# Splitting the first W1 block load in two, reordering the start-up transposes and the first high/low split, and merging the b0 semaphores

A Trainium2 kernel in raw Bass, reviewed for correctness before it was run.

## The reference

~~~python
import numpy as np
import jax
import jax.numpy as jnp
def _softmax(x, axis=-1):
    return jax.nn.softmax(x, axis=axis)
def _gelu(x):
    return jax.nn.gelu(x, approximate=True)
def _silu(x):
    return jax.nn.silu(x)
def _sigmoid(x):
    return jax.nn.sigmoid(x)
def _layernorm(x, axis=-1, eps=1e-05):
    m = jnp.mean(x, axis=axis, keepdims=True)
    v = jnp.var(x, axis=axis, keepdims=True)
    return (x - m) / jnp.sqrt(v + eps)
def _scatter_add(tgt, idx, src, axis=0):
    return tgt.at[idx].add(src)
def _segment_sum(src, seg, n):
    return jax.ops.segment_sum(src, seg, n)
kernel_name = 'mk_cond_resid_d2_seqx_r4_ffe75e'
def setup_inputs(seed: int=0):
    np.random.seed(seed)
    _w = jnp.asarray
    def _rec_inputs():
        import jax
        import jax.numpy as jnp
        _rk = jax.random.key(seed)
        x = -0.000125 + 0.9999 * jax.random.normal(jax.random.fold_in(_rk, 1), (8, 256, 1024), jnp.float32)
        _lenS = 256 - jax.random.randint(jax.random.fold_in(_rk, 7), (8,), 0, max(1, 256 // 4) + 1, jnp.int32)
        _lenS2 = 256 - jax.random.randint(jax.random.fold_in(_rk, 8), (8,), 0, max(1, 256 // 4) + 1, jnp.int32)
        itok_B_0_2 = jax.random.randint(jax.random.fold_in(_rk, 11), (8,), 0, 3, jnp.int32)
        itok_B_0_23 = jax.random.randint(jax.random.fold_in(_rk, 12), (8,), 0, 24, jnp.int32)
        return (x, itok_B_0_2, itok_B_0_23)
    x, itok_B_0_2, itok_B_0_23 = _rec_inputs()
    def _L0_cond_setup():
        import jax, jax.numpy as jnp
        import numpy as np
        B, S, D_IN, D_OUT = (4, 512, 1024, 1024)
        R, NUM_LABELERS = (32, 5)
        LORA_SCALING = 16 / 32
        key = jax.random.key(seed)
        k1, k2, k3, k4, k5 = jax.random.split(key, 5)
        x = jax.random.normal(k1, (B, S, D_IN), dtype=jnp.float32)
        labeler_index = jax.random.randint(k2, (B,), 0, NUM_LABELERS, dtype=jnp.int64)
        W = jax.random.normal(k3, (D_OUT, D_IN), dtype=jnp.float32) * 0.02
        lora_A = jax.random.normal(k4, (NUM_LABELERS, D_IN, R), dtype=jnp.float32) * 0.02
        lora_B_w = jax.random.normal(k5, (D_OUT, R), dtype=jnp.float32) * 0.02
        return {'x': x, 'labeler_index': labeler_index, 'W': W, 'lora_A': lora_A, 'lora_B_w': lora_B_w}
    _L0_cond_all = _L0_cond_setup()
    _L0_cond_in = {k: v for k, v in _L0_cond_all.items() if k in ('W', 'lora_A', 'lora_B_w')}
    del _L0_cond_all
    def _L1_cond_setup():
        import jax, jax.numpy as jnp
        import numpy as np
        R = 16
        ALPHA = 32
        SCALING = ALPHA / R
        SLOTS = 32
        IN_F = 1024
        OUT_F = 1024
        B, T = (8, 256)
        key = jax.random.key(seed)
        k1, k2, k3, k4, k5, k6 = jax.random.split(key, 6)
        x = jax.random.normal(k1, (B, T, IN_F), dtype=jnp.float32)
        adapter_mapping = jax.random.randint(k2, (B,), 0, SLOTS, dtype=jnp.int32)
        W = jax.random.normal(k3, (OUT_F, IN_F), dtype=jnp.float32) * 0.02
        b = jax.random.normal(k4, (OUT_F,), dtype=jnp.float32) * 0.02
        lora_As = jax.random.normal(k5, (SLOTS, IN_F, R), dtype=jnp.float32) * 0.02
        lora_Bs = jax.random.normal(k6, (SLOTS, R, OUT_F), dtype=jnp.float32) * 0.02
        return {'x': x, 'adapter_mapping': adapter_mapping, 'W': W, 'b': b, 'lora_As': lora_As, 'lora_Bs': lora_Bs}
    _L1_cond_all = _L1_cond_setup()
    _L1_cond_in = {k: v for k, v in _L1_cond_all.items() if k in ('W', 'b', 'lora_As', 'lora_Bs')}
    del _L1_cond_all
    return {'x': x, 'itok_B_0_2': itok_B_0_2, 'itok_B_0_23': itok_B_0_23, 'L0_cond_W': _L0_cond_in['W'], 'L0_cond_lora_A': _L0_cond_in['lora_A'], 'L0_cond_lora_B_w': _L0_cond_in['lora_B_w'], 'L1_cond_W': _L1_cond_in['W'], 'L1_cond_b': _L1_cond_in['b'], 'L1_cond_lora_As': _L1_cond_in['lora_As'], 'L1_cond_lora_Bs': _L1_cond_in['lora_Bs']}
def reference(x, itok_B_0_2, itok_B_0_23, L0_cond_W, L0_cond_lora_A, L0_cond_lora_B_w, L1_cond_W, L1_cond_b, L1_cond_lora_As, L1_cond_lora_Bs):
    import jax
    import jax.numpy as jnp
    def _L0_cond_ref(x, labeler_index, W, lora_A, lora_B_w):
        import jax, jax.numpy as jnp
        import numpy as np
        B, S, D_IN, D_OUT = (4, 512, 1024, 1024)
        R, NUM_LABELERS = (32, 5)
        LORA_SCALING = 16 / 32
        base = jnp.einsum('bsi,oi->bso', x, W)
        labelers_A = lora_A[labeler_index]
        low = jnp.einsum('bsi,bir->bsr', x, labelers_A)
        delta = jnp.einsum('bsr,or->bso', low, lora_B_w) * LORA_SCALING
        return base + delta
    def _L1_cond_ref(x, adapter_mapping, W, b, lora_As, lora_Bs):
        import jax, jax.numpy as jnp
        import numpy as np
        R = 16
        ALPHA = 32
        SCALING = ALPHA / R
        SLOTS = 32
        IN_F = 1024
        OUT_F = 1024
        B, T = (8, 256)
        base_out = jnp.einsum('bti,oi->bto', x, W) + b
        A = lora_As[adapter_mapping]
        Bm = lora_Bs[adapter_mapping]
        lora_h = jnp.einsum('bti,bir->btr', x, A)
        lora_out = jnp.einsum('btr,bro->bto', lora_h, Bm)
        return base_out + lora_out * SCALING
    x = x + _L0_cond_ref(x, itok_B_0_2, L0_cond_W, L0_cond_lora_A, L0_cond_lora_B_w)
    x = x + _L1_cond_ref(x, itok_B_0_23, L1_cond_W, L1_cond_b, L1_cond_lora_As, L1_cond_lora_Bs)
    return x
_drawn_inputs = setup_inputs
def setup_inputs(seed=0):
    import zlib
    import numpy as np
    out = dict(_drawn_inputs(seed))
    spreads = {}
    factors = {'L1_cond_b': 5.047}
    for name, (base, spread) in spreads.items():
        noise = np.random.default_rng([zlib.crc32(name.encode()), seed]).standard_normal(out[name].shape)
        drawn = base * np.exp(spread * noise) if base else spread * noise
        out[name] = jnp.asarray(drawn.astype(out[name].dtype))
    for name, factor in factors.items():
        out[name] = (out[name] * factor).astype(out[name].dtype)
    return out
~~~

## The kernel before

This version passed the check below.

Parts that the change does not touch are left out, as marked.

~~~python
from contextlib import ExitStack
import concourse.bass as bass
from concourse import mybir
F32 = mybir.dt.float32
F32R = mybir.dt.float32r
BF16 = mybir.dt.bfloat16
I32 = mybir.dt.int32
ALU = mybir.AluOpType
COPY = mybir.ActivationFunctionType.Copy
P = 128
LORA0_SCALE = 16 / 32
LORA1_SCALE = 32 / 16
def two_layer_lora_kernel(nc, x, label0, slot1, w0, a0, b0w, w1, bias, a1, b1, out):
    B, S, D = x.shape
    NL, _, R0 = a0.shape
    NS, _, R1 = a1.shape
    KT = D // P
    CH = S
    G1 = B * R1
    H = D // 2
    HK = KT // 2
    GR = P // 32
    assert (S, D, R0, R1, B) == (256, 1024, 32, 16, 8)
    base = (nc.sbuf_base + 31) // 32 * 32
    SLOT = HK * H * 4
    EYE = 23 * SLOT
    INDEX = EYE + P * 4
    B0A1 = INDEX + 256
    U = B0A1 + 1280
    P_HI = U + 3 * S * 4
    P_LO = P_HI + D * 4
# ... lines 32 to 34 left out
    CT = B0_RAW + 12 * R0 * 4
    C = CT + 3 * H * 4
# ... lines 37 to 70 left out
    vt4, vt4_lo, vt4_hi = big("vt4", 22, F32), big("vt4_lo", 22), big("vt4_hi", 7)
    raw = at("raw", [P, KT * CH], F32, 5 * SLOT)
    xt = at("xt", [P, 4, HK, P], F32, 10 * SLOT)
    lhs = at("lhs", [P, 16, KT, CH], F32R, 6 * SLOT)
    lhs_lo, lhs_hi = lhs[:, 0, :, :], lhs[:, 15, :, :]
    s_sum = at("s_sum", [P, 4, HK, P], F32, 8 * SLOT)
# ... lines 77 to 85 left out
    b0a1_parts = at("b0a1_parts", [P, G1], F32R, 4 * SLOT)
    b0a1_all = at("b0a1_all", [R0, G1], F32, B0A1 + P * 4)
    b0_st = at("b0_st", [P, 12, P], F32R, B0_ST)
    b0_raw = at("b0_raw", [P, 12, R0], F32, B0_RAW)
    a1_raw = at("a1_raw", [P, KT, B, R1], F32, CT)
    a1_st = at("a1_st", [P, KT, 2, G1], F32R, C)
    a1_hi, a1_lo = a1_st[:, :, 0, :], a1_st[:, :, 1, :]
    a1d_hi = at("a1d_hi", [P, HK, G1], F32R, B1_RAW)
    a1d = at("a1d", [P, HK, G1], F32, B1_RAW + HK * G1 * 4)
    a1d_lo = at("a1d_lo", [P, HK, G1], F32R, B1_RAW + HK * G1 * 4)
    ct = at("ct", [G1, D], F32, CT)
    q_part = at("q_part", [R0, H], F32, CT + D * 4)
    q = at("q", [R0, H], F32, U + S * 4)
    c_hi = at("c_hi", [P, KT, G1], F32R, C)
    c_lo = at("c_lo", [P, KT, G1], F32R, C + KT * G1 * 4)
    ac = at("ac", [P, KT, P], F32R, B0_ST)
    a0_raw = at("a0_raw", [P, KT, R0], F32, B0_RAW)
    u_st = at("u_st", [P, S], F32R, U)
    u_sum = at("u_sum", [64, S], F32, U + S * 4)
# ... lines 105 to 107 left out
    e_p = at("e_p", [P, H], F32R, P_LO + H * 4)
    e_hi = at("e_hi", [P, H], F32R, B0_ST + KT * P * 4)
    bias_mask = at("bias_mask", [P, 1], F32, B0A1 + 1024)
    low_mask = at("low_mask", [P, 1], F32, B0A1 + 1056)
    u_part = at("u_part", [64, S], F32, U + 2 * S * 4)
    p_hi = at("p_hi", [P, D], F32R, P_HI)
    b1_raw = at("b1_raw", [P, D], F32, B1_RAW)
    m1_sum = at("m1_sum", [P, H], F32, CT)
    u2_sum = at("u2_sum", [P, H], F32, CT + H * 4)
    z_sum = at("z_sum", [P, H], F32, CT + 2 * H * 4)
    with ExitStack() as ctx:
        bank = [ctx.enter_context(nc.psum_tensor(f"bank{n}", [P, 512], F32)) for n in range(8)]
        def sem(name):
            return ctx.enter_context(nc.semaphore(name))
        index_in = sem("index_in")
        n11_in = [sem(f"n11_in{j}") for j in range(HK)]
        n21_in = [sem(f"n21_in{j}") for j in range(HK)]
        n22_in = [sem(f"n22_in{j}") for j in range(2)]
        n12_in = [sem(f"n12_in{j}") for j in range(2)]
        a11_in = [sem(f"a11_in{j}") for j in range(HK)]
        a12_in = [sem(f"a12_in{j}") for j in range(HK)]
        a22_in = [sem(f"a22_in{j}") for j in range(2)]
        a21_in = [sem(f"a21_in{j}") for j in range(2)]
        b0_in, a1_in, bias_in = sem("b0_in"), sem("a1_in"), sem("bias_in")
        x_in, a0_in, b1_in = sem("x_in"), sem("a0_in"), sem("b1_in")
        y_out = [sem(f"y_out{n}") for n in range(4)]
        index_steps = sem("index_steps")
        eye_steps = sem("eye_steps")
        zeroed = sem("zeroed")
        b0s_made, b0_hi_made, b0_lo_made = sem("b0s_made"), sem("b0_hi_made"), sem("b0_lo_made")
        a1d_made, a1_hi_made, a1_lo_made = sem("a1d_made"), sem("a1_hi_made"), sem("a1_lo_made")
        q_done, q_part_made, q_made = sem("q_done"), sem("q_part_made"), sem("q_made")
        p_q_made, p_ql_made = sem("p_q_made"), sem("p_ql_made")
        b0a1_done, b0a1_part_made, b0a1_all_made = sem("b0a1_done"), sem("b0a1_part_made"), sem("b0a1_all_made")
        b0a1_hi_made, b0a1_lo_made = sem("b0a1_hi_made"), sem("b0a1_lo_made")
        ct_done, ct_made, ct_turned = sem("ct_done"), sem("ct_made"), sem("ct_turned")
        c_hi_made, c_lo_made = sem("c_hi_made"), sem("c_lo_made")
        T22_AT, T12_AT, T21_AT = (4, 5, 8, 9), (6, 7, 10, 11), (12, 13, 14, 15)
        n_eyed, w0_eyed, turned = sem("n_eyed"), sem("w0_eyed"), sem("turned")
        w1_made, w1_hi_made, w1_lo_made = sem("w1_made"), sem("w1_hi_made"), sem("w1_lo_made")
        w0_hi_made, w0_lo_made = sem("w0_hi_made"), sem("w0_lo_made")
        t_hi_made, t_lo_made = sem("t_hi_made"), sem("t_lo_made")
        T3_AT, T2_AT, T1_AT, T4_AT = 0, 2, 4, 6
        vs_hi_made, vs_lo_made = sem("vs_hi_made"), sem("vs_lo_made")
        S3_AT, S2_AT, S1_AT, S4_AT = 0, 2, 4, 6
# ... lines 153 to 183 left out
        BANK_A, BANK_B, BANK_C, BANK_D, BANK_E, U_BANK = bank[:6]
        LOW = bank[0:4]
        HIGH = [bank[5], bank[4], bank[7], bank[6]]
        TURN_BANK = [bank[n] for n in (6, 7, 4, 5, 6, 7, 4, 5, 6, 7, 4, 6, 7, 4, 6, 7)]
        TURNED_THERE = {2: 0, 4: 0, 5: 1, 6: 2, 7: 3, 8: 4, 9: 5, 10: 6, 11: 8, 12: 9, 13: 10, 14: 11, 15: 12}
        FIRST_BANK = [TURN_BANK[0], TURN_BANK[2]]
        Q_BANK = [bank[5], bank[6]]
        C_BANK = [bank[4], bank[5]]
        B0A1_BANK = bank[7]
        HALF_BANK = [bank[6], bank[7]]
        CT_BANK = [bank[4], bank[7]]
        C11, C12, C21, C22 = range(4)
        halves = [slice(0, H), slice(H, D)]
        ROW_TILE = {C11: 0, C12: 0, C21: 1, C22: 1}
        HALF = {C11: 0, C12: 1, C21: 0, C22: 1}
        PAIR = [slice(0, 2), slice(2, 4)]
        sides = [slice(0, H // 2), slice(H // 2, H)]
        def quarter(t, g):
            return t[:, HK * (g % 2):HK * (g % 2) + HK, P * (g // 2):P * (g // 2) + P]
        def last_half(h):
            dst = out[B - 1, :, sides[h]].rearrange("(p odd) i -> odd p i", odd=2)
            return dst[0], y[:, C11, sides[h]]
        def both_parts(k):
            return lhs[:, 0:16:15, k, :]
        @block.sync
        def _(sp):
            w0_v = w0.rearrange("(b j p) (a i) -> p b j a i", b=2, p=P, a=2)
            w1_v = w1.rearrange("(n t p) (b j k) -> p n t b j k", n=2, p=P, b=2, k=P)
            def load_a(tile, a, b, j, there):
                sp.dma_start(tile[:, j, :], w0_v[:, b, j, a, :]).then_inc(there, 16)
            def load_n(tile, n, b, j, there):
                sp.dma_start(tile[:, j, :, :], w1_v[:, n, :, b, j, :]).then_inc(there, 16)
            for j in range(HK):
                load_n(n11, 0, 0, j, n11_in[j])
                load_a(a11, 0, 0, j, a11_in[j])
                if j == 2:
                    sp.dma_start(index[0:1, 0:B], label0.rearrange("(o b) -> o b", o=1)).then_inc(index_in, 16)
                    sp.dma_start(index[0:1, B:2 * B], slot1.rearrange("(o b) -> o b", o=1)).then_inc(index_in, 16)
            for h in range(2):
                for j in range(2 * h, 2 * h + 2):
                    load_n(n22, 1, 1, j, n22_in[h])
                for j in range(2 * h, 2 * h + 2):
                    load_n(n12, 1, 0, j, n12_in[h])
                for j in range(2 * h, 2 * h + 2):
                    load_a(a21, 1, 0, j, a21_in[h])
                if h == 0:
                    sp.dma_start(b0_raw[:, 0:KT, :], b0w.rearrange("(t p) r -> p t r", p=P)).then_inc(b0_in, 16)
            for j in range(HK):
                load_a(a22, 1, 1, j, a22_in[j // 2])
            for j in range(HK):
                load_n(n21, 0, 1, j, n21_in[j])
            for j in range(HK):
                load_a(a12, 0, 1, j, a12_in[j])
# ... lines 237 to 242 left out
                for g in range(GR):
                    src = x[bass.DynSlice(b, 1), :, :].rearrange("o (sl sb) (t i) -> sl (o sb t) i", sl=32, i=P)
                    sp.dma_start(raw[32 * g:32 * g + 32, :].rearrange("p (st r) -> p st r", r=32),
                                 src[:, :, 32 * g:32 * g + 32]).then_inc(x_in, 16)
            def load_a0(b):
                lab = sp.value_load(index_ok[0:1, bass.DynSlice(b, 1)], min_val=0, max_val=NL - 1)
                src = a0[bass.DynSlice(lab, 1), :, :].rearrange("o (t p) k -> p (o t) k", p=P)
                sp.dma_start(a0_raw[:, :, :], src).then_inc(a0_in, 16)
            def load_b1(b):
                which = sp.value_load(index_ok[0:1, bass.DynSlice(b + B, 1)], min_val=0, max_val=NS - 1)
                src = b1[bass.DynSlice(which, 1), :, :].rearrange("o r n -> (o r) n")
                for row in (96, 96 + R1):
                    sp.dma_start(b1_raw[row:row + R1, :], src).then_inc(b1_in, 16)
                for n in range(4):
                    sp.dma_start(e_raw[32 * n:32 * n + R1, :], src[:, halves[HALF[n]]]).then_inc(b1_in, 16)
            sp.wait_ge(b0_lo_made, 1)
            load_a0(0)
            sp.wait_ge(q_done, 1)
            load_x(0)
            sp.wait_ge(zeroed, 3)
            for n in range(4):
                for row in (32 * n + R1, 32 * n + R1 + 1):
                    src = bias.rearrange("(o n) -> o n", o=1)[:, halves[HALF[n]]]
                    sp.dma_start(e_raw[row:row + 1, :], src).then_inc(bias_in, 16)
            sp.wait_ge(ct_done, 2)
            load_b1(0)
            sp.wait_ge(xt_made, 4)
            load_x(1)
            def store(b, n):
                sp.wait_ge(c_made[n], b + 1)
                dst = out[bass.DynSlice(b, 1), :, H * (n % 2):H * (n % 2) + H].rearrange(
# ... lines 274 to 303 left out
        def _(pool):
# ... lines 305 to 311 left out
            def add_eye_n(tile, j, made):
                tt(tile[:, j, j, :], tile[:, j, j, :], eye[:, :], ALU.add, made)
            def add_eye_a(tile, j, made):
                part = tile[:, j, P * j:P * j + P]
                tt(part, part, eye[:, :], ALU.add, made)
            pool.wait_ge(a11_in[0], 16)
            add_eye_a(a11, 0, w0_eyed)
            pool.wait_ge(n_eyed, 1)
            for j in range(1, HK):
                pool.wait_ge(n11_in[j], 16)
                add_eye_n(n11, j, n_eyed)
                if j == 1:
                    pool.wait_ge(w0_eyed, 2)
                else:
                    pool.wait_ge(a11_in[j], 16)
                    add_eye_a(a11, j, w0_eyed)
            pool.wait_ge(w0_eyed, HK)
            nc.gpsimd.memset(b0_st[:, :, :].bitcast(F32), 0.0).then_inc(zeroed, 1)
            pool.wait_ge(zeroed, 1)
            nc.gpsimd.memset(u_st[32:64, :].bitcast(F32), 0.0).then_inc(zeroed, 1)
# ... lines 332 to 354 left out
            def adapter_columns(b):
                cols = bass.DynSlice(b * R1, R1)
                for at_col in (R0, R0 + R1):
                    nc.gpsimd.tensor_copy(ac[:, :, at_col:at_col + R1],
                                          c_hi[:, :, cols].bitcast(F32)).then_inc(ac_c_made, 1)
                    nc.gpsimd.tensor_copy(ac[:, :, 64 + at_col:64 + at_col + R1],
                                          c_lo[:, :, cols].bitcast(F32)).then_inc(ac_c_made, 1)
            def b0a1_columns(b):
                part = b0a1_parts[:, bass.DynSlice(b * R1, R1)]
                for at_col in (R0, R0 + R1):
                    nc.gpsimd.tensor_copy(b0a1[:, at_col:at_col + R1], part.bitcast(F32)).then_inc(ac_c_made, 1)
            pool.wait_ge(c_lo_made, 2)
# ... lines 367 to 384 left out
        def _(act):
            def copy(out_ap, in_ap, made, scale=1.0):
                nc.scalar.activation(out_ap, in_ap, COPY, scale=scale).then_inc(made, 1)
            def high(tile, of, part, made):
                copy(tile[:, part, :], of[:, part, :], made)
            def bank_copy(tile, m, ps, made):
                copy(tile[:, m, :], ps[:, :], made)
            def a11_high(j):
                act.wait_ge(a11_in[j], 16)
                act.wait_ge(w0_eyed, j + 1)
                high(a11_hi, a11, j, w0_hi_made)
            def b11_high(j):
                act.wait_ge(turned, j + 1)
                bank_copy(b11_hi, j, TURN_BANK[j], w1_hi_made)
            def b11_copy(j):
                act.wait_ge(w1_lo_made, j + 2)
                bank_copy(b11, j, TURN_BANK[j], w1_made)
            act.wait_ge(turned, 1)
            copy(b11_hi[:, 0, sides[0]], FIRST_BANK[0][:, sides[0]], w1_hi_made)
            for h in range(2):
                act.wait_ge(w1_lo_made, h + 1)
                copy(b11[:, 0, sides[h]], FIRST_BANK[h][:, sides[h]], w1_made)
            b11_high(1)
            b11_copy(1)
            act.wait_ge(w0_hi_made, 3)
            for j in range(2, HK):
                a11_high(j)
                b11_high(j)
            for j in range(2, HK):
                b11_copy(j)
            def b22_copies(h):
                for j in range(2 * h, 2 * h + 2):
                    act.wait_ge(turned, T22_AT[j] + 1)
                    bank_copy(b22, j, TURN_BANK[T22_AT[j]], w1_made)
            def s3_high(h):
                act.wait_ge(s3_made, h + 1)
                high(s3_hi, s3, PAIR[h], vs_hi_made)
            def t3_high(h):
                act.wait_ge(t3_made, 2 * h + 2)
                high(t3_hi, t3, PAIR[h], t_hi_made)
            b22_copies(0)
            act.wait_ge(b0_in, 16)
            act.wait_ge(zeroed, 1)
            act.wait_ge(b0s_made, 1)
            copy(b0_st[:, :, 0:R0], b0_raw[:, :, :], b0_hi_made)
            s3_high(0)
            t3_high(0)
            b22_copies(1)
            for m in range(HK):
                act.wait_ge(v_done, M1 + m + 1)
                bank_copy(m1, m, LOW[m], vm1_made)
            s3_high(1)
            t3_high(1)
            def s2_t2_high(h):
                act.wait_ge(t2_made, h + 1)
                high(t2_hi, t2, PAIR[h], t_hi_made)
                act.wait_ge(s2_made, h + 1)
                high(s2_hi, s2, PAIR[h], vs_hi_made)
            act.wait_ge(turned, T22_AT[HK - 1] + 1)
            s2_t2_high(0)
# ... lines 445 to 450 left out
            for j in range(HK):
                act.wait_ge(turned, T21_AT[j] + 1)
                bank_copy(b21_hi, j, TURN_BANK[T21_AT[j]], w1_hi_made)
                bank_copy(b21, j, TURN_BANK[T21_AT[j]], w1_made)
            act.wait_ge(v_done, M6 + HK)
# ... lines 456 to 461 left out
            def p_high(h):
                act.wait_ge(q_made, h + 1)
                copy(p_hi[0:R0, halves[h]], q[:, :], p_q_made)
                copy(p_hi[64:64 + R0, halves[h]], q[:, :], p_q_made)
            q_half(0)
            for h in range(2):
                high(b22_hi, b22, PAIR[h], w1_hi_made)
            act.wait_ge(a1d_made, 1)
            copy(a1d_hi[:, :, :], a1d[:, :, :], a1_hi_made, LORA1_SCALE)
# ... lines 471 to 474 left out
            for h in range(2):
                high(s1_hi, s1, PAIR[h], vs_hi_made)
            act.wait_ge(b0a1_done, 1)
            copy(q_part[:, 0:G1], B0A1_BANK[64:96, 0:G1], b0a1_part_made, LORA0_SCALE)
            act.wait_ge(vs_lo_made, S2_AT + 2)
            for h in range(2):
                act.wait_ge(s4_made, h + 1)
                high(s4_hi, s4, PAIR[h], vs_hi_made)
            act.wait_ge(b0a1_all_made, 2)
            q_half(1)
# ... lines 485 to 487 left out
            for h in range(2):
                act.wait_ge(w0_eyed, HK + 2 * h + 2)
                high(a22_hi, a22, PAIR[h], w0_hi_made)
            def v11_high(m):
                act.wait_ge(v11_made, m + 1)
                copy(v11_hi[:, m, :], v11[:, m, :], v11_hi_made)
            for h in range(2):
                high(t1_hi, t1, PAIR[h], t_hi_made)
            for m in range(HK - 1):
                v11_high(m)
# ... lines 498 to 550 left out
            def batch(b, first, final):
# ... lines 552 to 564 left out
                act.wait_ge(u_sum_made, b + 1)
                copy(u_st[0:R0, :], u_sum[0:R0, :], u0_hi_made)
                copy(u_st[96:96 + R0, :], u_sum[0:R0, :], u0_hi_made)
                if not final:
                    a_high(b + 1, 0)
# ... lines 570 to 607 left out
            batch(B - 1, False, True)
        @block.vector
        def _(dve):
            def tt(out_ap, one, other, op, made):
                nc.vector.tensor_tensor(out_ap, one, other, op).then_inc(made, 1)
            def low(tile, of, hi, part, made):
                tt(tile[:, part, :], of[:, part, :], hi[:, part, :].bitcast(F32), ALU.subtract, made)
            def adapter_numbers():
                dve.wait_ge(index_in, 32)
                nc.vector.tensor_copy(index_f[:, :], index[:, :]).then_inc(index_steps, 1)
                dve.wait_ge(index_steps, 1)
                for n, (lo, hi) in ((NL, (0, B)), (NS, (B, 2 * B))):
                    last = nc.vector.tensor_scalar(index_wrap[:, lo:hi], index_f[:, lo:hi], 0.0, float(n),
                                                   ALU.is_lt, ALU.mult)
                last.then_inc(index_steps, 1)
                dve.wait_ge(index_steps, 2)
                tt(index_f[:, :], index_f[:, :], index_wrap[:, :], ALU.add, index_steps)
                dve.wait_ge(index_steps, 3)
                for n, (lo, hi) in ((NL, (0, B)), (NS, (B, 2 * B))):
                    last = nc.vector.tensor_scalar(index_ok[:, lo:hi], index_f[:, lo:hi], 0.0, float(n - 1),
                                                   ALU.max, ALU.min)
                last.then_inc(index_steps, 1)
            def b11_low(j):
                dve.wait_ge(w1_hi_made, j + 2)
                tt(b11_lo[:, j, :], TURN_BANK[j][:, :], b11_hi[:, j, :].bitcast(F32), ALU.subtract, w1_lo_made)
            def a11_low(j):
                dve.wait_ge(w0_hi_made, j + 2)
                low(a11_lo, a11, a11_hi, j, w0_lo_made)
            dve.wait_ge(eye_steps, 2)
            dve.wait_ge(n11_in[0], 16)
            tt(n11[:, 0, 0, :], n11[:, 0, 0, :], eye[:, :], ALU.add, n_eyed)
            def a11_high(j, cols):
                nc.vector.tensor_copy(a11_hi[:, j, cols], a11[:, j, cols]).then_inc(w0_hi_made, 1)
            dve.wait_ge(half_turned, 1)
            nc.vector.tensor_copy(b11_hi[:, 0, sides[1]], FIRST_BANK[1][:, sides[1]]).then_inc(w1_hi_made, 1)
            for j in range(2):
                dve.wait_ge(a11_in[j], 16)
                if j == 0:
                    a11_high(0, sides[1])
                else:
                    part = a11[:, j, P * j:P * j + P]
                    tt(part, part, eye[:, :], ALU.add, w0_eyed)
                dve.wait_ge(w0_eyed, j + 1)
                a11_high(j, slice(0, H) if j else sides[0])
                if j == 0:
                    dve.wait_ge(w1_hi_made, 2)
                    for h in range(2):
                        tt(b11_lo[:, 0, sides[h]], FIRST_BANK[h][:, sides[h]], b11_hi[:, 0, sides[h]].bitcast(F32),
                           ALU.subtract, w1_lo_made)
                else:
                    b11_low(j)
                a11_low(j)
            adapter_numbers()
            for j in range(2, HK):
                a11_low(j)
                b11_low(j)
            def b0_sum():
                dve.wait_ge(b0_in, 16)
                tt(b0_raw[:, KT:12, :], b0_raw[:, 0:HK, :], b0_raw[:, HK:KT, :], ALU.add, b0s_made)
            def b0_low():
                dve.wait_ge(b0s_made, 1)
                dve.wait_ge(b0_hi_made, 1)
                tt(b0_st[:, :, 64:64 + R0], b0_raw[:, :, :], b0_st[:, :, 0:R0].bitcast(F32), ALU.subtract, b0_lo_made)
            def t1_sum(j):
                dve.wait_ge(w1_made, j + 2)
                tt(t1[:, j, :], TURN_BANK[T12_AT[j]][:, :], b11[:, j, :], ALU.subtract, t1_made)
            def t3_sum(j):
                dve.wait_ge(turned, T12_AT[j] + 1)
                dve.wait_ge(w1_made, HK + j + 2)
                tt(t3[:, j, :], TURN_BANK[T12_AT[j]][:, :], b22[:, j, :], ALU.subtract, t3_made)
            def t3_low(h):
                dve.wait_ge(t_hi_made, T3_AT + h + 1)
                low(t3_lo, t3, t3_hi, PAIR[h], t_lo_made)
            def s3_low(h):
                dve.wait_ge(vs_hi_made, S3_AT + h + 1)
                low(s3_lo, s3, s3_hi, PAIR[h], vs_lo_made)
            def v11_low(m):
                dve.wait_ge(v11_hi_made, m + 1)
                low(v11_lo, v11, v11_hi, m, v11_lo_made)
            def q_half(h):
                dve.wait_ge(q_part_made, h + 1)
                if h:
                    dve.wait_ge(p_q_made, 2)
                nc.vector.scalar_tensor_tensor(out=q[:, :], in0=Q_BANK[h][0:R0, :], scalar=LORA0_SCALE,
                                               in1=q_part[:, :], op0=ALU.mult, op1=ALU.add).then_inc(q_made, 1)
            def p_low(h):
                dve.wait_ge(p_q_made, 2 * h + 2)
                tt(p_hi[96:128, halves[h]], q[:, :], p_hi[0:R0, halves[h]].bitcast(F32), ALU.subtract, p_ql_made)
            def s3_sum(h):
                dve.wait_ge(turned, 2 * h + 2)
                dve.wait_ge(w0_eyed, HK)
                dve.wait_ge(a21_in[h], 32)
                tt(s3[:, PAIR[h], :], a21[:, PAIR[h], :], a11[:, PAIR[h], :], ALU.subtract, s3_made)
            def s1_sum(h):
                dve.wait_ge(w0_eyed, HK + 2 * h + 2)
                dve.wait_ge(s3_made, h + 1)
                tt(s1[:, PAIR[h], :], a21[:, PAIR[h], :], a22[:, PAIR[h], :], ALU.add, s1_made)
            def t2_sum(h):
                dve.wait_ge(t1_made, 2 * h + 2)
                tt(t2[:, PAIR[h], :], b22[:, PAIR[h], :], t1[:, PAIR[h], :], ALU.subtract, t2_made)
            def s2_sum(h):
                dve.wait_ge(s1_made, h + 1)
                tt(s2[:, PAIR[h], :], s1[:, PAIR[h], :], a11[:, PAIR[h], :], ALU.subtract, s2_made)
            def t2_low(h):
                dve.wait_ge(t_hi_made, T2_AT + h + 1)
                low(t2_lo, t2, t2_hi, PAIR[h], t_lo_made)
            def s2_low(h):
                dve.wait_ge(vs_hi_made, S2_AT + h + 1)
                low(s2_lo, s2, s2_hi, PAIR[h], vs_lo_made)
            def s1_low(h):
                dve.wait_ge(vs_hi_made, S1_AT + h + 1)
                dve.wait_ge(s2_made, h + 1)
                low(s1_lo, s1, s1_hi, PAIR[h], vs_lo_made)
            def a22_low(h):
                dve.wait_ge(w0_hi_made, 2 * HK + h + 2)
                dve.wait_ge(s1_made, h + 1)
                low(a22_lo, a22, a22_hi, PAIR[h], w0_lo_made)
            def b22_low(h):
                dve.wait_ge(w1_hi_made, 2 * HK + h + 2)
                dve.wait_ge(t2_made, h + 1)
                low(b22_lo, b22, b22_hi, PAIR[h], w1_lo_made)
            def s4_sum(h):
                dve.wait_ge(s2_made, h + 1)
                dve.wait_ge(w0_lo_made, HK + 2 * h + 2)
                tt(s4[:, PAIR[h], :], s2[:, PAIR[h], :], a12[:, PAIR[h], :], ALU.subtract, s4_made)
            def t4_sum(h):
                dve.wait_ge(t2_made, h + 1)
                dve.wait_ge(w1_made, 2 * HK + 2 * h + 3)
                tt(t4[:, PAIR[h], :], b21[:, PAIR[h], :], t2[:, PAIR[h], :], ALU.subtract, t4_made)
            s3_sum(0)
            b0_sum()
# ... lines 739 to 761 left out
            nc.vector.scalar_tensor_tensor(out=a1_lo[:, :, :], in0=raw_a1, scalar=LORA1_SCALE,
                                           in1=a1_hi[:, :, :].bitcast(F32), op0=ALU.mult,
                                           op1=ALU.subtract).then_inc(a1_lo_made, 1)
            tt(a1d[:, :, :], raw_a1[:, HK:KT, :], raw_a1[:, 0:HK, :], ALU.subtract, a1d_made)
            def b21_low(j):
# ... lines 767 to 785 left out
            nc.vector.scalar_tensor_tensor(out=a1d_lo[:, :, :], in0=a1d[:, :, :], scalar=LORA1_SCALE,
                                           in1=a1d_hi[:, :, :].bitcast(F32), op0=ALU.mult,
                                           op1=ALU.subtract).then_inc(a1_lo_made, 1)
            dve.wait_ge(b0a1_part_made, 1)
            nc.vector.scalar_tensor_tensor(out=b0a1_all[:, :], in0=B0A1_BANK[0:R0, 0:G1], scalar=LORA0_SCALE,
                                           in1=q_part[:, 0:G1], op0=ALU.mult, op1=ALU.add).then_inc(b0a1_all_made, 1)
            dve.wait_ge(b0a1_all_made, 1)
            nc.vector.scalar_tensor_tensor(out=b0a1_all[:, :], in0=B0A1_BANK[0:R0, G1:2 * G1], scalar=LORA0_SCALE,
                                           in1=b0a1_all[:, :], op0=ALU.mult, op1=ALU.add).then_inc(b0a1_all_made, 1)
            s1_low(0)
            s1_low(1)
# ... lines 797 to 870 left out
            def b1_low(b):
                dve.wait_ge(b1_hi_made, 2 * b + 2)
                nc.vector.scalar_tensor_tensor(out=e_p[:, :], in0=e_hi[:, :].bitcast(F32), scalar=bias_mask[:, 0:1],
                                               in1=e_raw[:, :], op0=ALU.mult, op1=ALU.add).then_inc(b1_lo_made, 1)
            def a_low(b, g):
                dve.wait_ge(a_hi_made[g], b + 1)
# ... lines 877 to 895 left out
            def u_low(b):
                dve.wait_ge(u_hi_made, b + 1)
                nc.vector.scalar_tensor_tensor(out=u_st[32:64, :], in0=hh[32:64, :].bitcast(F32),
                                               scalar=low_mask[32:64, 0:1], in1=u_sum[32:64, :], op0=ALU.mult,
                                               op1=ALU.add).then_inc(u_lo_made, 1)
            for g in range(4):
                a_low(0, g)
# ... lines 903 to 1029 left out
        def _(pe):
            def mm(ps, lhsT, rhs, start, stop, more=False):
                return nc.tensor.matmul(ps, lhsT, rhs, start=start, stop=stop, skip_group_check=more)
            def warm_up(turns, cols=H // 2):
                ones = nc.const_aps.tensor(1.0, [P, cols], BF16)
                for n in range(turns):
# ... lines 1036 to 1038 left out
            taken = ([(w1_made, j + 2) for j in range(HK)] + [(w1_made, HK + 2), (w1_made, HK + 3)]
                     + [(t1_made, 1), (t1_made, 2)] + [(w1_made, HK + 4), (w1_made, HK + 5)]
                     + [(t1_made, 3), (t1_made, 4)] + [(w1_lo_made, HK + 2)])
            def turn(tile, j, n, eyed=0):
                ps = TURN_BANK[n]
# ... lines 1044 to 1050 left out
            def turn_b11(j):
                pe.wait_ge(n11_in[j], 16)
                turn(n11, j, j, j + 1)
            def turn_b22(j):
                pe.wait_ge(n22_in[j // 2], 32)
# ... lines 1056 to 1071 left out
            A11, A12, A22 = (a11_hi, a11_lo), (a12_hi, a12_lo), (a22_hi, a22_lo)
            B11, B21, B22 = (b11_hi, b11_lo), (b21_hi, b21_lo), (b22_hi, b22_lo)
            S1, S2, S3, S4 = (s1_hi, s1_lo), (s2_hi, s2_lo), (s3_hi, s3_lo), (s4_hi, s4_lo)
            T1, T2, T3, T4 = (t1_hi, t1_lo), (t2_hi, t2_lo), (t3_hi, t3_lo), (t4_hi, t4_lo)
            def vm1_high(j):
                pe.wait_ge(w1_hi_made, j + 2)
                if j > 0:
                    pe.wait_ge(w0_hi_made, j + 2)
                for m in (2, 3, 0, 1) if j == 0 else range(HK):
                    if j == 0 and m in (0, 2):
                        pe.wait_ge(w0_hi_made, 2 - m // 2)
                    mm(LOW[m][:, :], row_tile(a11_hi, j, m), b11_hi[:, j, :], j == 0, False)
                pe.wait_ge(w1_lo_made, j + 2)
                for m in range(HK):
                    mm(LOW[m][:, :], row_tile(a11_hi, j, m), b11_lo[:, j, :], False, False)
            def vm1_low(j):
                pe.wait_ge(w0_lo_made, j + 1)
                for m in range(HK):
                    last = mm(LOW[m][:, :], row_tile(a11_lo, j, m), b11_hi[:, j, :], False, j == HK - 1)
                    if j == HK - 1:
                        last.then_inc(v_done, 1)
            def by_halves(h, a, b, m, done):
                for j in (2 * h, 2 * h + 1):
                    last = step(LOW[m], a, b, j, m, False, j == HK - 1, True)
                if h == 1:
                    last.then_inc(done, 1)
            def q_step(ps, k, b, j, start, stop):
                mm(ps[:, :], b0_st[:, k, :], b[0][:, j, :], start, False)
                return mm(ps[:, :], b0_st[:, k, :], b[1][:, j, :], False, stop)
            def c_step(ps, a, b, j, start, stop):
                mm(ps[:, :], a[0], b[0][:, j, :], start, False)
                mm(ps[:, :], a[0], b[1][:, j, :], False, False)
                return mm(ps[:, :], a[1], b[0][:, j, :], False, stop)
            def c_first(half, b):
                for j in range(HK):
                    k = HK * half + j
                    last = c_step(C_BANK[0], (a1_hi[:, k, :], a1_lo[:, k, :]), b, j, k == 0, k == KT - 1)
                return last
            warm_up(14)
            pe.wait_ge(eye_steps, 2)
            pe.wait_ge(n11_in[0], 16)
            for t in (2, 3, 1, 0):
                if t == 0:
                    pe.wait_ge(n_eyed, 1)
                last = nc.tensor.transpose(FIRST_BANK[t // 2][:, P * t:P * t + P], n11[:, 0, t, :], eye[:, :])
                if t == 3:
                    last.then_inc(half_turned, 1)
            last.then_inc(turned, 1)
            warm_up(5, P)
            vm1_high(0)
            turn_b11(1)
            vm1_low(0)
            vm1_high(1)
            turn_b11(2)
            turn_b11(3)
            vm1_low(1)
            vm1_high(2)
            turn_b22(0)
            turn_b22(1)
            turn_b12(0)
            turn_b12(1)
            vm1_low(2)
            vm1_high(3)
            turn_b22(2)
            turn_b22(3)
            vm1_low(3)
            pe.wait_ge(b0_lo_made, 1)
            pe.wait_ge(t1_made, 2)
            for j in range(HK):
                q_step(Q_BANK[0], j, B11, j, j == 0, False)
            turn_b12(2)
            turn_b12(3)
            for h in range(2):
                pe.wait_ge(vs_lo_made, S3_AT + h + 1)
                pe.wait_ge(t_lo_made, T3_AT + h + 1)
                for m in range(HK):
                    if h == 0:
                        pe.wait_ge(vm1_made, m + 1)
                    by_halves(h, S3, T3, m, v_done)
            for h in range(2):
                pe.wait_ge(vs_lo_made, S2_AT + h + 1)
                pe.wait_ge(t_lo_made, T2_AT + h + 1)
# ... lines 1154 to 1162 left out
            for j in range(HK):
                pe.wait_ge(w1_lo_made, HK + j + 2)
                last = q_step(Q_BANK[0], HK + j, B21, j, False, j == HK - 1)
            last.then_inc(q_done, 1)
# ... lines 1167 to 1170 left out
            c_first(1, A12).then_inc(ct_done, 1)
            for k in range(KT):
                last = mm(B0A1_BANK[:, 0:2 * G1], b0_st[:, k, :],
                          a1_st[:, k, :, :].rearrange("p part g -> p (part g)"), k == 0, k == KT - 1)
            last.then_inc(b0a1_done, 1)
            for j in range(HK):
                q_step(Q_BANK[1], j, T3, j, j == 0, False)
            pe.wait_ge(w1_lo_made, 2 * HK + 3)
            for j in range(HK):
                last = q_step(Q_BANK[1], KT + j, B22, j, False, j == HK - 1)
            last.then_inc(q_done, 1)
            for m in range(HK):
# ... lines 1183 to 1353 left out
_INS = ["x", "itok_B_0_2", "itok_B_0_23", "L0_cond_W", "L0_cond_lora_A", "L0_cond_lora_B_w",
        "L1_cond_W", "L1_cond_b", "L1_cond_lora_As", "L1_cond_lora_Bs"]
def kernel(**inputs):
# ... lines 1357 to 1363 left out
    for name in _INS:
        a = _np.ascontiguousarray(inputs[name])
        arrays[f"in_{name}"] = a
        args.append(nc.dram_tensor(f"in_{name}", a.shape, _mybir.dt.from_np(a.dtype), kind="ExternalInput").ap())
    out = nc.dram_tensor("out", inputs["x"].shape, _mybir.dt.float32, kind="ExternalOutput").ap()
# ... lines 1369 to 1372 left out
~~~

## The change

The first block of `n11` is loaded as two DMAs with separate semaphores, so the tensor engine can begin its opening transposes once half the block has landed. The halves swap roles: the vector engine takes columns `sides[0]` as soon as `half_turned` fires and makes their low part at once, while the scalar engine takes `sides[1]`. The warm-up matmuls are rebalanced around the earlier start. The three b0 semaphores become one step counter, `b0_steps`.

~~~diff
--- before.py
+++ after.py
@@ -120,8 +120,9 @@
         def sem(name):
             return ctx.enter_context(nc.semaphore(name))
         index_in = sem("index_in")
         n11_in = [sem(f"n11_in{j}") for j in range(HK)]
+        n11_half_in = sem("n11_half_in")
         n21_in = [sem(f"n21_in{j}") for j in range(HK)]
         n22_in = [sem(f"n22_in{j}") for j in range(2)]
         n12_in = [sem(f"n12_in{j}") for j in range(2)]
         a11_in = [sem(f"a11_in{j}") for j in range(HK)]
@@ -133,9 +134,9 @@
         y_out = [sem(f"y_out{n}") for n in range(4)]
         index_steps = sem("index_steps")
         eye_steps = sem("eye_steps")
         zeroed = sem("zeroed")
-        b0s_made, b0_hi_made, b0_lo_made = sem("b0s_made"), sem("b0_hi_made"), sem("b0_lo_made")
+        b0_steps = sem("b0_steps")
         a1d_made, a1_hi_made, a1_lo_made = sem("a1d_made"), sem("a1_hi_made"), sem("a1_lo_made")
         q_done, q_part_made, q_made = sem("q_done"), sem("q_part_made"), sem("q_made")
         p_q_made, p_ql_made = sem("p_q_made"), sem("p_ql_made")
         b0a1_done, b0a1_part_made, b0a1_all_made = sem("b0a1_done"), sem("b0a1_part_made"), sem("b0a1_all_made")
@@ -213,9 +214,13 @@
                 sp.dma_start(tile[:, j, :], w0_v[:, b, j, a, :]).then_inc(there, 16)
             def load_n(tile, n, b, j, there):
                 sp.dma_start(tile[:, j, :, :], w1_v[:, n, :, b, j, :]).then_inc(there, 16)
             for j in range(HK):
-                load_n(n11, 0, 0, j, n11_in[j])
+                if j == 0:
+                    for h, there in ((0, n11_half_in), (1, n11_in[0])):
+                        sp.dma_start(n11[:, 0, PAIR[h], :], w1_v[:, 0, PAIR[h], 0, 0, :]).then_inc(there, 16)
+                else:
+                    load_n(n11, 0, 0, j, n11_in[j])
                 load_a(a11, 0, 0, j, a11_in[j])
                 if j == 2:
                     sp.dma_start(index[0:1, 0:B], label0.rearrange("(o b) -> o b", o=1)).then_inc(index_in, 16)
                     sp.dma_start(index[0:1, B:2 * B], slot1.rearrange("(o b) -> o b", o=1)).then_inc(index_in, 16)
@@ -254,9 +259,9 @@
                 for row in (96, 96 + R1):
                     sp.dma_start(b1_raw[row:row + R1, :], src).then_inc(b1_in, 16)
                 for n in range(4):
                     sp.dma_start(e_raw[32 * n:32 * n + R1, :], src[:, halves[HALF[n]]]).then_inc(b1_in, 16)
-            sp.wait_ge(b0_lo_made, 1)
+            sp.wait_ge(b0_steps, 3)
             load_a0(0)
             sp.wait_ge(q_done, 1)
             load_x(0)
             sp.wait_ge(zeroed, 3)
@@ -399,9 +404,9 @@
             def b11_copy(j):
                 act.wait_ge(w1_lo_made, j + 2)
                 bank_copy(b11, j, TURN_BANK[j], w1_made)
             act.wait_ge(turned, 1)
-            copy(b11_hi[:, 0, sides[0]], FIRST_BANK[0][:, sides[0]], w1_hi_made)
+            copy(b11_hi[:, 0, sides[1]], FIRST_BANK[1][:, sides[1]], w1_hi_made)
             for h in range(2):
                 act.wait_ge(w1_lo_made, h + 1)
                 copy(b11[:, 0, sides[h]], FIRST_BANK[h][:, sides[h]], w1_made)
             b11_high(1)
@@ -424,10 +429,10 @@
                 high(t3_hi, t3, PAIR[h], t_hi_made)
             b22_copies(0)
             act.wait_ge(b0_in, 16)
             act.wait_ge(zeroed, 1)
-            act.wait_ge(b0s_made, 1)
-            copy(b0_st[:, :, 0:R0], b0_raw[:, :, :], b0_hi_made)
+            act.wait_ge(b0_steps, 1)
+            copy(b0_st[:, :, 0:R0], b0_raw[:, :, :], b0_steps)
             s3_high(0)
             t3_high(0)
             b22_copies(1)
             for m in range(HK):
@@ -633,15 +638,21 @@
             def a11_low(j):
                 dve.wait_ge(w0_hi_made, j + 2)
                 low(a11_lo, a11, a11_hi, j, w0_lo_made)
             dve.wait_ge(eye_steps, 2)
-            dve.wait_ge(n11_in[0], 16)
+            dve.wait_ge(n11_half_in, 16)
             tt(n11[:, 0, 0, :], n11[:, 0, 0, :], eye[:, :], ALU.add, n_eyed)
             def a11_high(j, cols):
                 nc.vector.tensor_copy(a11_hi[:, j, cols], a11[:, j, cols]).then_inc(w0_hi_made, 1)
             dve.wait_ge(half_turned, 1)
-            nc.vector.tensor_copy(b11_hi[:, 0, sides[1]], FIRST_BANK[1][:, sides[1]]).then_inc(w1_hi_made, 1)
+            nc.vector.tensor_copy(b11_hi[:, 0, sides[0]], FIRST_BANK[0][:, sides[0]]).then_inc(w1_hi_made, 1)
+            def b11_first_low(h):
+                tt(b11_lo[:, 0, sides[h]], FIRST_BANK[h][:, sides[h]], b11_hi[:, 0, sides[h]].bitcast(F32),
+                   ALU.subtract, w1_lo_made)
             for j in range(2):
+                if j == 0:
+                    dve.wait_ge(w1_hi_made, 1)
+                    b11_first_low(0)
                 dve.wait_ge(a11_in[j], 16)
                 if j == 0:
                     a11_high(0, sides[1])
                 else:
@@ -650,11 +661,9 @@
                 dve.wait_ge(w0_eyed, j + 1)
                 a11_high(j, slice(0, H) if j else sides[0])
                 if j == 0:
                     dve.wait_ge(w1_hi_made, 2)
-                    for h in range(2):
-                        tt(b11_lo[:, 0, sides[h]], FIRST_BANK[h][:, sides[h]], b11_hi[:, 0, sides[h]].bitcast(F32),
-                           ALU.subtract, w1_lo_made)
+                    b11_first_low(1)
                 else:
                     b11_low(j)
                 a11_low(j)
             adapter_numbers()
@@ -662,13 +671,12 @@
                 a11_low(j)
                 b11_low(j)
             def b0_sum():
                 dve.wait_ge(b0_in, 16)
-                tt(b0_raw[:, KT:12, :], b0_raw[:, 0:HK, :], b0_raw[:, HK:KT, :], ALU.add, b0s_made)
+                tt(b0_raw[:, KT:12, :], b0_raw[:, 0:HK, :], b0_raw[:, HK:KT, :], ALU.add, b0_steps)
             def b0_low():
-                dve.wait_ge(b0s_made, 1)
-                dve.wait_ge(b0_hi_made, 1)
-                tt(b0_st[:, :, 64:64 + R0], b0_raw[:, :, :], b0_st[:, :, 0:R0].bitcast(F32), ALU.subtract, b0_lo_made)
+                dve.wait_ge(b0_steps, 2)
+                tt(b0_st[:, :, 64:64 + R0], b0_raw[:, :, :], b0_st[:, :, 0:R0].bitcast(F32), ALU.subtract, b0_steps)
             def t1_sum(j):
                 dve.wait_ge(w1_made, j + 2)
                 tt(t1[:, j, :], TURN_BANK[T12_AT[j]][:, :], b11[:, j, :], ALU.subtract, t1_made)
             def t3_sum(j):
@@ -1106,19 +1114,21 @@
                 for j in range(HK):
                     k = HK * half + j
                     last = c_step(C_BANK[0], (a1_hi[:, k, :], a1_lo[:, k, :]), b, j, k == 0, k == KT - 1)
                 return last
-            warm_up(14)
+            warm_up(11)
             pe.wait_ge(eye_steps, 2)
-            pe.wait_ge(n11_in[0], 16)
-            for t in (2, 3, 1, 0):
+            pe.wait_ge(n11_half_in, 16)
+            for t in (1, 0, 2, 3):
                 if t == 0:
                     pe.wait_ge(n_eyed, 1)
+                if t == 2:
+                    pe.wait_ge(n11_in[0], 16)
                 last = nc.tensor.transpose(FIRST_BANK[t // 2][:, P * t:P * t + P], n11[:, 0, t, :], eye[:, :])
-                if t == 3:
+                if t == 0:
                     last.then_inc(half_turned, 1)
             last.then_inc(turned, 1)
-            warm_up(5, P)
+            warm_up(8, P)
             vm1_high(0)
             turn_b11(1)
             vm1_low(0)
             vm1_high(1)
@@ -1134,9 +1144,9 @@
             vm1_high(3)
             turn_b22(2)
             turn_b22(3)
             vm1_low(3)
-            pe.wait_ge(b0_lo_made, 1)
+            pe.wait_ge(b0_steps, 3)
             pe.wait_ge(t1_made, 2)
             for j in range(HK):
                 q_step(Q_BANK[0], j, B11, j, j == 0, False)
             turn_b12(2)
~~~

## The check

The check is the build for the chip, then a run in the instruction-level simulator with its race detector on. The run must end, and the outputs must be finite and agree with the reference within bounds. The ways it can end:

A. it passes
B. a data race: two accesses to the same memory (SBUF, PSUM or DRAM) that nothing orders, a PSUM bank conflict among them
C. a semaphore race: a wait that different increments can meet, or an increment or clear that is not ordered with a wait and can change what the wait sees
D. deadlock or hang: instructions wait on each other for ever, whether the build finds the cycle, the simulator stops, or the run times out
E. NaN or inf turns up in an output or on the way
F. wrong values: finite, but they differ from the reference by more than the check allows
G. a read of memory that was never written or still holds another tile's data, or an access out of bounds
H. the build refuses the kernel: no space, an operand or instruction that the hardware rules do not allow, or a check of the builder such as low-precision accumulation
I. the chip stops the program with an error

## The review, before the run

**Split load.** `n11[:, 0, PAIR[h], :]` and `w1_v[:, 0, PAIR[h], 0, 0, :]` are both [128, 2, 128]. Half 0 holds t = 0, 1 and signals `n11_half_in`; half 1 holds t = 2, 3 and signals `n11_in[0]`. Each semaphore has one DMA and a wait of 16. The vector engine's eye add touches only t = 0 and waits on `n11_half_in`. Visible waits on `n11_in[j]` elsewhere have j ≥ 1. Safe.

**Transposes.** The order is now 1, 0, 2, 3. t = 0 still waits for `n_eyed`, and t = 2 waits for `n11_in[0]`. `half_turned` goes on t = 0, which completes bank 6 (`FIRST_BANK[0]`). `turned` goes on t = 3, which completes bank 4. The vector engine reads bank 6 while PE writes bank 4, so no bank is shared.

**Later bank use.** The scalar engine reads bank 4 after `turned`. `b11_first_low(1)` reads bank 4 only after `w1_hi_made` reaches 2. The scalar copies into `b11` wait for `w1_lo_made` 1 and 2, which only the vector engine increments at this stage. PE refills banks 4 and 6 after `(w1_made, 2)`. Safe.

**b0_steps.** `b0_sum` makes 1. The scalar engine waits for 1 and makes 2. `b0_low` waits for 2 and makes 3. SP and PE wait for 3. Every increment is ordered behind the preceding wait, so the merge is sound, provided the omitted lines do not use the old names.

**Warm-up.** The counts change from 14 to 11 and from 5 to 8. The target bank is in omitted lines. The earlier version ran five of these while banks 4 and 6 were being read, so a fixed bank or a rotation over `LOW` stays safe.

**w1_hi_made: least trusted.** It has two first increments on two engines:
- The vector engine's `tensor_copy(b11_hi[:, 0, sides[0]], ...)`, released by `half_turned`.
- The scalar engine's `copy(b11_hi[:, 0, sides[1]], ...)`, released by `turned`.

Nothing orders one against the other. `turned` depends on PE, on the DMAs and on `n_eyed`, but not on completion of the vector copy. Before the change this was harmless, because the first waits on the semaphore asked for 2 and so needed both increments.

The change adds `dve.wait_ge(w1_hi_made, 1)` before `b11_first_low(0)`, which reads `b11_hi[:, 0, sides[0]]`. The wait means "my own copy has finished", but a value of 1 may equally come from the scalar copy of the other half. If the second DMA half is already present, t = 2 and t = 3 follow at once and the scalar copy runs alongside the vector copy. Should it finish first, the wait passes while the vector copy may still be writing `sides[0]`. Program order does not save the read: the Trainium skill's VectorE page says a read after a write on this engine without a semaphore can see stale data.

In the likely timing the vector copy finishes first and the numbers come out right. Even then, the scalar increment is unordered against both the vector copy's increment and the wait for 1, which is what a race detector looks for.

The rest of the file avoids this shape. `act.wait_ge(w0_hi_made, 3)` holds back scalar increments until the vector ones are in. `pool.wait_ge(w0_eyed, 2)` does the same for that counter. `half_turned` is kept apart from `turned`. A separate semaphore for the vector half would close the hole.

**Deadlock.** The vector engine's wait for 1 is met by its own copy. Its wait for 2 needs the scalar copy, which needs only `turned`. The scalar engine then waits for `w1_lo_made` 1. There is no cycle.

**Numerics and initialisation.** Values are unchanged, and both halves of `b11_hi` and `b11_lo` are written before `vm1_high(0)` uses them.

Chances: A 0.14, B 0.08, C 0.72, D 0.01, E 0.01, F 0.01, G 0.01, H 0.01, I 0.01.

Forecast: C

## The result

The version failed with a semaphore race.

~~~text
SemaphoreRace: DVE (I-1082) waits for semaphore $162 w1_hi_made >= 1, which can be met by DVE (I-1080) (incremented it to 1) and also by Activation (I-710) (incremented it to 2): on hardware the wait may pass after either.
~~~

## The repair

A later version passed the same check. Against the failing version:

~~~diff
--- before.py
+++ after.py
@@ -399,18 +399,19 @@
                 act.wait_ge(w0_eyed, j + 1)
                 high(a11_hi, a11, j, w0_hi_made)
             def b11_high(j):
                 act.wait_ge(turned, j + 1)
                 bank_copy(b11_hi, j, TURN_BANK[j], w1_hi_made)
             def b11_copy(j):
                 act.wait_ge(w1_lo_made, j + 2)
                 bank_copy(b11, j, TURN_BANK[j], w1_made)
             act.wait_ge(turned, 1)
+            act.wait_ge(w1_hi_made, 1)
             copy(b11_hi[:, 0, sides[1]], FIRST_BANK[1][:, sides[1]], w1_hi_made)
             for h in range(2):
                 act.wait_ge(w1_lo_made, h + 1)
                 copy(b11[:, 0, sides[h]], FIRST_BANK[h][:, sides[h]], w1_made)
             b11_high(1)
             b11_copy(1)
             act.wait_ge(w0_hi_made, 3)
             for j in range(2, HK):
                 a11_high(j)
~~~

## Why

**The fault.** The semaphore `w1_hi_made` gets its first two increments from two different engines. The vector engine adds one with `nc.vector.tensor_copy(b11_hi[:, 0, sides[0]], FIRST_BANK[0][:, sides[0]]).then_inc(w1_hi_made, 1)`, released by `half_turned`. The scalar engine adds one with `copy(b11_hi[:, 0, sides[1]], FIRST_BANK[1][:, sides[1]], w1_hi_made)`, released by `turned`.

In the failing version nothing makes the scalar copy follow the completion of the vector copy. `turned` rises after the last transpose. That depends on the tensor engine, the second DMA half and the eye add, but not on the vector engine having copied bank 6.

The change then adds `dve.wait_ge(w1_hi_made, 1)` before `b11_first_low(0)`. That subtraction reads `b11_hi[:, 0, sides[0]]`, so the wait has to mean that the vector copy is done. A count of 1 says only that one of the two copies is done.

**How the message arises.** In the simulated run the vector copy came first. The tool reports DVE (I-1080) "incremented it to 1" and Activation (I-710) "incremented it to 2". The order in that run was therefore the harmless one. The check objects because the Activation increment is ordered neither after the wait of I-1082 nor after the vector copy's increment, so on another timing it could be the one that meets the wait.

**Why it passed before.** The two increments were already unordered, with the halves the other way round. Every printed wait that could fall among them asked for 2: `dve.wait_ge(w1_hi_made, 2)` on the vector engine, and `pe.wait_ge(w1_hi_made, j + 2)` with j = 0 on the tensor engine. A count of 2 needs both increments, whichever comes first.

**The repair.** The printed repair is one line, `act.wait_ge(w1_hi_made, 1)`, placed before the scalar copy. At that point the scalar engine has not yet incremented the semaphore, so only the vector copy can bring it to 1. The scalar increment then always takes it from 1 to 2, and the vector engine's wait for 1 can be met by its own copy alone.

This cures the fault, since the wait now stands for the data that `b11_first_low(0)` reads. It adds no cycle: the vector copy waits for `half_turned`, which does not depend on the scalar engine. The printed repair leaves the split load, the transpose order, the warm-up counts and `b0_steps` as they were, and the version passed, so none of those made the check fail.

**Not settled.** The evidence does not show how often the scalar copy would finish first, whether the failing run's values were right, or what the added wait costs in time. A separate semaphore for the vector half would also separate the two meanings; not run.

## On a chip

It could do harm: if the scalar copy completes first, the wait passes early and `b11_first_low(0)` may read parts of `b11_hi` that the vector copy has not yet landed, giving a wrong low part with no error. This rests on the code and on the Trainium skill's page "VectorE: DVE Perf Modes", which reports stale reads between dependent instructions on that engine without a semaphore. No chip run is shown, and the simulated run had the harmless order.

## The review in hindsight

The review was right. The deciding step was to list who increments `w1_hi_made` and what releases each: "Nothing orders one against the other." It then compared the smallest awaited value before and after the change, 2 against 1, and saw that "a value of 1 may equally come from the scalar copy of the other half."

It also expected the order that the tool recorded, with the vector copy first, and did not take that for safety. It pointed to `act.wait_ge(w0_hi_made, 3)` as the file's own guard against this shape, and the repair has the same form. The remedy it offered, a separate semaphore, differs from the one taken and was not run. No real flaw shows in the argument.

## What to carry to other kernels

When a change adds a wait for a smaller value on an existing semaphore, list every increment that could bring the count there and the engine each comes from. If two engines increment it with no order between them, a wait for fewer than all of those increments may pass before the one it is meant for has come. Here the repair made the second engine wait for the first count before it increments. A separate semaphore for each producer is another way to try, and every later wait that counts on the shared semaphore must then be recounted. A simulated run in which the right increment arrives first does not show that the wait is sound.
